# A change to a kernel

A Trainium2 kernel in raw Bass. Each change is traced through the code before it is run; then its result is given, and at the end why.

## The inputs

From the reference program:

~~~python
kernel_name = 'mk_macaron_d1_jaxref_r4_07f131'
~~~

The reference program's inputs, by name, type and shape:

~~~text
L0_attn_x: float32 [4, 1024, 256]
L0_attn_ln1_w: float32 [256]
L0_attn_ln2_w: float32 [256]
L0_attn_wq: float32 [256, 256]
L0_attn_wk: float32 [256, 256]
L0_attn_wv: float32 [256, 256]
L0_attn_wo: float32 [256, 256]
L0_attn_wi: float32 [256, 16]
L0_attn_bi: float32 [16]
L0_attn_wf: float32 [256, 16]
L0_attn_bf: float32 [16]
L0_attn_w_gate: float32 [256, 704]
L0_attn_w_up: float32 [256, 704]
L0_attn_w_down: float32 [704, 256]
L0_ffn_gate_W: float32 [8, 256]
L0_ffn_gate_b: float32 [8]
L0_ffn_wi_W: float32 [1024, 256]
L0_ffn_wi_b: float32 [1024]
L0_ffn_wo_W: float32 [256, 1024]
L0_ffn_wo_b: float32 [256]
L0_ffn_lora_A: float32 [8, 4, 256]
L0_ffn_lora_B: float32 [8, 1024, 4]
~~~

## The kernel

This version passes the check below. Parts that the changes do not touch are left out, as marked.

~~~python
import numpy as np
import concourse.bass as bass
import concourse.mybir as mybir
from concourse.alu_op_type import AluOpType as ALU
P = 128
N_SEQ, SEQ, D = 4, 1024, 256
TILES = 4
BLOCK = TILES * P
BLOCKS = N_SEQ * SEQ // BLOCK
DC = D // P
F = 1024
FT = F // P
E, R = 8, 4
ER = E * R
GW = E + ER
H, HD = 16, 16
HV = HD + 1
HH = P // HD
I = 704
IT = -(-I // P)
KI = D + 2 * H
QUAD = 4
NQ = H // QUAD
# ... lines 24 to 30 left out
class Signal:
    def __init__(self, sem, per, step=1):
        self.sem, self.per, self.step = sem, per, step
    def at(self, run, count):
        value = (run * self.per + count) * self.step
# ... lines 36 to 71 stand in the diff
    with ctx:
        def sb(name, shape, dt=F32):
            return ctx.enter_context(nc.sbuf_tensor(name, shape, dt))
        def sig(name, per=1, step=1):
            return Signal(ctx.enter_context(nc.semaphore(name)), per, step)
        ident = sb("ident", [P, P])
        ident4 = sb("ident4", [P, QUAD * P])
        headmask = sb("headmask", [P, DC * HH * HV])
        headsel = sb("headsel", [H, DC, P])
        prio = sb("prio", [P, TILES, E])
        zeros = sb("zeros", [H, P])
# ... lines 83 to 85 left out
        wi_h, wi_l = pair("wi", [P, DC, F])
        wo_h, wo_l = pair("wo", [P, FT, D])
        wq_h, wq_l = pair("wq", [P, DC, D])
        wkv_h, wkv_l = pair("wkv", [P, DC, KI + D])
        wao_h, wao_l = pair("wao", [P, DC, D])
        wgu_h, wgu_l = pair("wgu", [P, DC, 2 * I])
        wd_h, wd_l = pair("wd", [P, IT, D])
# ... lines 93 to 95 left out
        half_wo_b = sb("half_wo_b", [P, D])
        gate_bias = sb("gate_bias", [P, 2 * H])
        ln1 = sb("ln1", [P, DC])
        ln2 = sb("ln2", [P, DC])
# ... lines 100 to 107 left out
        xT = sb("xT", [P, DC, BLOCK])
        xT_h, xT_l = pair("xT", [P, DC, BLOCK])
# ... lines 110 to 118 left out
        fT = narrow[0:H].rearrange("h (j t) -> h j t", j=TILES)
        fTz = narrow[32:32 + H].rearrange("h (j t) -> h j t", j=TILES)
        u_hi = narrow[2 * ER:LS]
        r_h = sb("r_h", [P, 2, BLOCK], F32R)
        r_l = sb("r_l", [P, 2, BLOCK], F32R)
# ... lines 124 to 129 left out
        hT_h, hT_l = pair("hT", [P, DC, BLOCK])
# ... lines 131 to 140 left out
        decay = sb("decay", [P, TILES * H + DC * TILES])
# ... lines 142 to 152 left out
        yT_h, yT_l = pair("yT", [P, DC, P])
        th, gm = pt[:, 0], pt[:, 1]
        m_h = sb("m_h", [P, 2, BLOCK], F32R)
        m_l = sb("m_l", [P, 2, BLOCK], F32R)
        wo_b = y[:, 0]
        psum = [ctx.enter_context(nc.psum_tensor(f"bank{n}", [P, 512], F32)) for n in range(8)]
        T, U, A = psum[0:2], psum[2:4], psum[4:8]
        parts_d = nc.dram_tensor("parts_scratch", (2, 3, H, HD, BLOCK), BF16).ap()
        f_d = nc.dram_tensor("f_scratch", (TILES, NQ, QUAD * P), F32).ap()
        s_const = sig("const_loaded", 1, 16)
# ... lines 163 to 172 left out
        f_tr, f_x32, f_xh, f_xl = sig("f_tr", DC), sig("f_x32", DC), sig("f_xh", DC), sig("f_xl", DC)
        f_route, f_sel, f_u = sig("f_route"), sig("f_sel", 6), sig("f_u", 3)
        f_uT, f_uh, f_ul = sig("f_uT"), sig("f_uh", 2), sig("f_ul")
        f_up, f_rh, f_rl, f_dn, f_y = sig("f_up", FT), sig("f_rh", FT), sig("f_rl", FT), sig("f_dn", FT), sig("f_y", TILES)
        a_stats, a_mean, a_small = sig("a_stats", 2 * TILES), sig("a_mean", 11), sig("a_small", 7)
        a_pow = sig("a_pow", 3)
        a_z, a_h, a_xc, a_xx = sig("a_z", TILES), sig("a_h", 2 * TILES), sig("a_xc"), sig("a_xx")
        a_tr, a_hh, a_hl = sig("a_tr", 2 * DC), sig("a_hh", 2 * DC), sig("a_hl", 2 * DC)
        a_q, a_q32 = sig("a_q", DC), sig("a_q32", DC)
        a_pa, a_r1, a_pb, a_pc = sig("a_pa", 2 * DC), sig("a_r1", 2 * DC), sig("a_pb", 2 * DC), sig("a_pc", 2 * DC)
        a_kv, a_k32, a_g, a_clip = sig("a_kv", 2 * TILES), sig("a_k32", TILES), sig("a_g", TILES), sig("a_clip", TILES)
        a_i, a_tf, a_v, a_f = sig("a_i", TILES), sig("a_tf", TILES), sig("a_v", TILES), sig("a_f", TILES)
        a_kT, a_fT, a_fTs, a_cum = sig("a_kT", DC), sig("a_fT"), sig("a_fTs", 2), sig("a_cum", TILES)
        a_dT, a_dec = sig("a_dT"), sig("a_dec")
        d_parts = sig("d_parts", 2 * 3 * DC, 16)
# ... lines 188 to 190 left out
        a_D, a_S, a_P, a_wv, a_O = (sig(n, TILES * NQ) for n in ("a_D", "a_S", "a_P", "a_wv", "a_O"))
        a_oi, a_t1, a_o, a_den, a_y = sig("a_oi", TILES), sig("a_t1", TILES), sig("a_o", TILES), sig("a_den", 3 * TILES), sig("a_y", TILES)
        a_state, a_cm, a_cb = sig("a_state", TILES), sig("a_cm", TILES), sig("a_cb", 2 * TILES + 2)
        a_yT, a_yh, a_yl, a_wo, a_x2 = (sig(n, TILES) for n in ("a_yT", "a_yh", "a_yl", "a_wo", "a_x2"))
        a_gu, a_th, a_m1, a_m, a_mh, a_ml, a_md = sig("a_gu", 2 * IT), sig("a_th", IT), sig("a_m1", IT), sig("a_m", IT), sig("a_mh", IT), sig("a_ml", IT), sig("a_md", IT)
# ... lines 196 to 198 left out
        early = [(z, a["wi"][0:P], wi_h[:, 0], wi_l[:, 0]), (xc, a["wi"][P:D], wi_h[:, 1], wi_l[:, 1]),
                 (x_mid, a["lora"], lora_b[0:LS2], None),
                 (hn, woT[:, 0:half_ft], wo_h[:, 0:half_ft], wo_l[:, 0:half_ft]),
                 (q32, woT[:, half_ft:FT], wo_h[:, half_ft:FT], wo_l[:, half_ft:FT])]
        n_early_lo = len(early) + 1
        wgu_in = [(a["wgu"][c * P:(c + 1) * P].unsqueeze(1), wgu_h[:, c:c + 1], wgu_l[:, c:c + 1], ln2[:, c:c + 1], 1.0)
                  for c in range(DC)]
        rows_of = lambda name: a[name].rearrange("(c p) n -> p c n", p=P)
        last_rows = I - (IT - 1) * P
        late = [(rows_of("wq"), wq_h, wq_l, ln1, 1.0), (rows_of("wkv"), wkv_h, wkv_l, ln1, 1.0),
                (rows_of("wao"), wao_h, wao_l, None, 1.0), *wgu_in,
                (a["wd"][0:(IT - 1) * P].rearrange("(c p) n -> p c n", p=P), wd_h[:, 0:IT - 1], wd_l[:, 0:IT - 1], None, 0.5),
                (a["wd"][(IT - 1) * P:I].unsqueeze(1), wd_h[0:last_rows, IT - 1:IT], wd_l[0:last_rows, IT - 1:IT], None, 0.5)]
        def late_stage(n):
            hi = late[n][1]
            rows, c, cols = hi.shape
            return arena[0:rows, n % 2, 0:c * cols].rearrange("p (c n) -> p c n", c=c)
        consts = [(ident[:], a["ident"]), (ident4[:], a["ident4"]), (headmask[:], a["headmask"]),
# ... lines 217 to 221 left out
                  (ln1[:], a["ln1"]), (ln2[:], a["ln2"])]
        def flat(ap):
            return ap.rearrange("p a b -> p (a b)") if len(ap.shape) == 3 else ap
        def held(engine, value):
            return value if isinstance(value, int) else engine.snap(value)
        def ffn1_run(b):
# ... lines 228 to 241 stand in the diff
            play(1, None, 0, 1, 2)
            with engine.Fori(2, BLOCKS) as t:
                play(t, t * 2 - 2, t - 1, t * 2 - 1, t * 2)
            play(BLOCKS, 2 * BLOCKS - 2, BLOCKS - 1, None, 2 * BLOCKS - 1)
            play(BLOCKS + 1, 2 * BLOCKS - 1, None, None, None)
        block = ctx.enter_context(nc.Block())
        @block.sync
        def _(sp):
            def load_x(b):
                sp.dma_start(x_in[:], a["x"][bass.ds(b, 1)].rearrange("a j p d -> p (a j) d")).then_inc(s_xin.sem, 16)
            sp.dma_start(x_in[:], a["x"][0].rearrange("j p d -> p j d")).then_inc(s_xin.sem, 16)
            for n, (stage, src, hi, lo) in enumerate(early):
                dst = stage[0:hi.shape[0]]
                if len(src.shape) == 2:
                    dst = flat(dst)
                sp.dma_start(dst, src).then_inc(s_early[n].sem, 16)
                if n == 0:
                    for to, of in consts:
                        sp.dma_start(to, of).then_inc(s_const.sem, 16)
            for n, (src, hi, lo, _, _) in enumerate(late):
                sp.wait_ge(s_late_lo.sem, s_late_lo.at(0, n - 1))
                sp.dma_start(late_stage(n), src).then_inc(s_late[n % 2].sem, 16)
            def load(run, b, first, k):
                if isinstance(b, int) and b == 0:
                    return
                value = held(sp, f_y.at(ffn1_run(b - 1), TILES))
                sp.wait_ge(s_const.sem, s_const.at(len(consts), 0))
                sp.wait_ge(f_y.sem, value)
                load_x(b)
            def fin(run, b, first, k):
                if not first:
                    value = held(sp, f_y.at(run, TILES))
                    sp.wait_ge(s_const.sem, s_const.at(len(consts), 0))
                    sp.wait_ge(f_y.sem, value)
                    sp.dma_start(out[bass.ds(b, 1)].rearrange("a j p d -> p (a j) d"), x_out[:]).then_inc(s_xout.sem, 16)
            def store_parts(b, u):
                for n, (sem, part) in enumerate(((a_pa, pa), (a_pb, pb), (a_pc, pc))):
                    sp.wait_ge(sem.sem, sem.at(b, DC * (u + 1)))
                    for m in range(DC):
                        sp.dma_start(parts_d[u, n, m * HH:(m + 1) * HH].rearrange("h e t -> (h e) t"), part[:, m]
                                     ).then_inc(d_parts.sem, 16)
            def q(b, m):
                if m == DC - 1:
                    sp.wait_ge(d_stack.sem, d_stack.at(b - 1, 2 * 2 * SLOTS))
                    store_parts(b, 0)
            def load_stack(b, half):
                sp.wait_ge(d_parts.sem, d_parts.at(b, 2 * 3 * DC))
                if half:
                    sp.wait_ge(a_S.sem, a_S.at(b, TILES * NQ // 2))
                else:
                    sp.wait_ge(a_S.sem, a_S.at(b - 1, TILES * NQ))
                for u, (dst, order) in enumerate(((qs, (0, 0, 1, 1, 0, 2)), (ks, (0, 1, 0, 1, 2, 0)))):
                    for slot, n in enumerate(order):
                        src = parts_d[u, n, :, :, half * (BLOCK // 2):(half + 1) * (BLOCK // 2)]
                        sp.dma_start(dst[slot * HD:(slot + 1) * HD], src.rearrange("h e t -> e h t")).then_inc(d_stack.sem, 16)
            def load_f(b, u):
                j, g = divmod(u, NQ)
                value = held(sp, d_f.at(b, NQ))
                sp.wait_ge(s_const.sem, s_const.at(len(consts), 0))
                sp.wait_ge(d_f.sem, value)
                sp.wait_ge(a_P.sem, a_P.at(b, u - NQ + 1))
                sp.wait_ge(a_wv.sem, a_wv.at(b, u - NQ + 1))
                sp.dma_start(dm[:, g], f_d[j, g].partition_broadcast(P)).then_inc(d_fb[g].sem, 16)
            def fT_(b, k):
                store_parts(b, 1)
                sp.wait_ge(a_fTs.sem, a_fTs.at(b, 1))
                for g in range(NQ):
                    sp.wait_ge(d_fb[g].sem, d_fb[g].at(b - 1, TILES))
                for g in range(NQ):
                    sp.dma_start(f_d[:, g].rearrange("j (h t) -> h j t", h=QUAD), fTz[QUAD * g:QUAD * (g + 1)]).then_inc(d_f.sem, 16)
                for u in range(NQ):
                    load_f(b, u)
            def mix(b, u):
                if u + NQ < TILES * NQ:
                    load_f(b, u + NQ)
            schedule(sp, {"f_load": load, "f_fin": fin, "a_q": q, "a_fT": fT_, "a_stack": load_stack, "a_mix": mix})
            sp.wait_ge(s_xout.sem, s_xout.at(BLOCKS, 0))
        @block.gpsimd
        def _(pool):
            nc.gpsimd.memset(minus_half[:], -0.5).then_inc(s_setup.sem, 1)
            def split_late():
                pool.wait_ge(s_const.sem, s_const.at(len(consts), 0))
                pool.wait_ge(s_early_lo.sem, s_early_lo.at(n_early_lo, 0))
                scaled = 0
                for n, (src, hi, lo, factors, const) in enumerate(late):
                    s = late_stage(n)
                    pool.wait_ge(s_late[n % 2].sem, s_late[n % 2].at(n // 2 + 1, 0))
                    if factors is not None:
# ... lines 330 to 333 left out
                    elif const != 1.0:
# ... lines 335 to 340 left out
            def ln(run, b, first, k):
                if isinstance(run, int) and run == 0:
                    pool.wait_ge(s_setup.sem, s_setup.at(n_setup, 0))
                pool.wait_ge(f_var.sem, f_var.at(run, 1))
                nc.gpsimd.tensor_tensor(f_rs[:], f_ve[:], minus_half[:], ALU.pow).then_inc(f_rstd.sem, 1)
                pool.wait_ge(f_xn.sem, f_xn.at(run, TILES))
# ... lines 347 to 352 stand in the diff
                nc.gpsimd.tensor_tensor(a_sm[:, 1], a_sm[:, 0], minus_half[:], ALU.pow).then_inc(a_pow.sem, 1)
                pool.wait_ge(a_small.sem, a_small.at(b, 6))
                nc.gpsimd.tensor_tensor(a_sm[:, 2], a_sm[:, 0], minus_half[:], ALU.pow).then_inc(a_pow.sem, 1)
                nc.gpsimd.tensor_copy(xc[:], x_mid[:]).then_inc(a_xc.sem, 1)
            def split(b, u):
                for m in range(DC):
                    n = DC * u + m
                    pool.wait_ge(a_pb.sem, a_pb.at(b, n + 1))
                    nc.gpsimd.tensor_tensor(pc[:, m], r1[:, m], pb[:, m], ALU.subtract).then_inc(a_pc.sem, 1)
            def mix(b, u):
                j, g = divmod(u, NQ)
                pool.wait_ge(a_D.sem, a_D.at(b, u + 1))
                if j:
                    pool.wait_ge(a_state.sem, a_state.at(b, j))
                else:
                    pool.wait_ge(a_state.sem, a_state.at(b - 1, TILES))
                w = dm[:, g].rearrange("p (h t) -> p h t", h=QUAD)[:, :, P - 1:P].to_broadcast([P, QUAD, HV])
                heads = slice(QUAD * g, QUAD * (g + 1))
                pool.wait_ge(a_v.sem, a_v.at(b, j + 1))
                nc.gpsimd.tensor_tensor(wv[:, heads], vp[:, j, heads], w, ALU.mult).then_inc(a_wv.sem, 1)
            def aln2(b, k):
# ... lines 374 to 376 left out
                nc.gpsimd.tensor_tensor(xc[:], xc[:], z[:], ALU.add).then_inc(a_xx.sem, 1)
            def gu(b, i):
                rows = P if i < IT - 1 else last_rows
                pool.wait_ge(a_mh.sem, a_mh.at(b, i + 1))
                if i > 1:
# ... lines 382 to 388 stand in the diff
            act.wait_ge(s_const.sem, s_const.at(len(consts), 0))
            nc.scalar.mul(half_wo_b[:], wo_b, 0.5).then_inc(s_setup.sem, 1)
            for n, (stage, src, hi, lo) in enumerate(early):
                act.wait_ge(s_early[n].sem, s_early[n].at(1, 0))
                nc.scalar.copy(flat(hi), flat(stage[0:hi.shape[0]])).then_inc(s_early_hi.sem, 1)
                if lo is None:
                    act.wait_ge(s_early_lo.sem, s_early_lo.at(n + 1, 0))
                    nc.scalar.copy(hi[LS:LS + 1], flat(stage[LS:LS + 1])).then_inc(s_early_hi.sem, 1)
# ... lines 397 to 404 stand in the diff
                act.wait_ge(f_uT.sem, f_uT.at(run, 1))
                nc.scalar.copy(u_st[0:2 * ER], T[1][0:2 * ER]).then_inc(f_uh.sem, 1)
                act.wait_ge(f_ul.sem, f_ul.at(run - 1, 1))
                nc.scalar.copy(u_hi.bitcast(F32R), T[1][2 * ER:LS]).then_inc(f_uh.sem, 1)
            def relu(run, b, first, f):
                act.wait_ge(f_up.sem, f_up.at(run, f + 1))
                act.wait_ge(f_dn.sem, f_dn.at(run, f - 1))
                nc.scalar.activation(r_h[:, f % 2], U[f % 2][:], ACT.Relu).then_inc(f_rh.sem, 1)
            def atr(b, k):
                for c in range(DC):
                    act.wait_ge(a_tr.sem, a_tr.at(b, c + 1))
                    act.wait_ge(a_gu.sem, a_gu.at(b - 1, 2 * IT))
                    nc.scalar.copy(hT_h[:, c], A[c][:]).then_inc(a_hh.sem, 1)
            def atr2(b, k):
                for c in range(DC):
                    act.wait_ge(a_tr.sem, a_tr.at(b, DC + c + 1))
                    act.wait_ge(a_kv.sem, a_kv.at(b, 2 * TILES))
                    nc.scalar.copy(hT_h[:, c], A[c][:]).then_inc(a_hh.sem, 1)
            def q(b, m):
                act.wait_ge(a_q.sem, a_q.at(b, m + 1))
                act.wait_ge(a_oi.sem, a_oi.at(b - 1, TILES))
                nc.scalar.copy(q32[:, m], A[2 + m][:]).then_inc(a_q32.sem, 1)
                act.wait_ge(d_parts.sem, d_parts.at(b - 1, 6 * DC))
                nc.scalar.copy(pa[:, m], A[2 + m][:]).then_inc(a_pa.sem, 1)
                second_part(b, m)
            def second_part(b, n):
                act.wait_ge(a_r1.sem, a_r1.at(b, n + 1))
                nc.scalar.copy(pb[:, n % DC], r1[:, n % DC]).then_inc(a_pb.sem, 1)
            def kv(b, j):
# ... lines 434 to 441 left out
            def kT(b, k):
# ... lines 443 to 458 left out
            def yT_(b, j):
# ... lines 460 to 465 left out
            def gu(b, i):
                rows = P if i < IT - 1 else last_rows
# ... lines 468 to 476 left out
        def _(dve):
# ... lines 478 to 507 left out
            def ln(run, b, first, k):
# ... lines 509 to 524 left out
            def tr(run, b, first, k):
                for c in range(DC):
                    dve.wait_ge(f_xh.sem, f_xh.at(run, c + 1))
                    v.tensor_tensor(xT_l[:, c], T[c][:], xT_h[:, c].bitcast(F32), ALU.subtract).then_inc(f_xl.sem, 1)
            def gate(run, b, first, k):
# ... lines 530 to 550 left out
            def lora(run, b, first, k):
# ... lines 552 to 558 left out
            def fin(run, b, first, k):
# ... lines 560 to 567 left out
            def aln(b, k):
# ... lines 569 to 589 left out
                for j in range(TILES):
                    dve.wait_ge(a_z.sem, a_z.at(b, j + 1))
                    v.tensor_scalar(hn[:, j], z[:, j], a_sm[:, 2, j:j + 1], None, ALU.mult).then_inc(a_h.sem, 1)
            def atr(b, k, n=0):
                for c in range(DC):
                    dve.wait_ge(a_hh.sem, a_hh.at(b, n + c + 1))
                    v.tensor_tensor(hT_l[:, c], A[c][:], hT_h[:, c].bitcast(F32), ALU.subtract).then_inc(a_hl.sem, 1)
            def q(b, m):
                dve.wait_ge(a_pa.sem, a_pa.at(b, m + 1))
                dve.wait_ge(a_pc.sem, a_pc.at(b, 0))
                v.tensor_tensor(r1[:, m], A[2 + m][:], pa[:, m], ALU.subtract).then_inc(a_r1.sem, 1)
            def kv(b, j):
                dve.wait_ge(a_k32.sem, a_k32.at(b, j + 1))
                dve.wait_ge(a_tf.sem, a_tf.at(b, 0))
                v.tensor_tensor(g32[:, j], A[0][:, D:D + 2 * H], gate_bias[:], ALU.add).then_inc(a_g.sem, 1)
                dve.wait_ge(a_g.sem, a_g.at(b, j + 1))
                v.tensor_scalar(g32[:, j, 0:H], g32[:, j, 0:H], -10.0, 10.0, ALU.max, ALU.min).then_inc(a_clip.sem, 1)
                dve.wait_ge(a_i.sem, a_i.at(b, j + 1))
                dve.wait_ge(a_kv.sem, a_kv.at(b, 2 * j + 2))
                v.tensor_tensor(vp[:, j, :, 0:HD], A[1][:, 0:D].rearrange("p (h d) -> p h d", h=H),
                                vp[:, j, :, HD:HV].to_broadcast([P, H, HD]), ALU.mult).then_inc(a_v.sem, 1)
                dve.wait_ge(a_tf.sem, a_tf.at(b, j + 1))
                v.tensor_scalar(fg[:, j], fg[:, j], 0.5, 0.5, ALU.mult, ALU.add).then_inc(a_f.sem, 1)
            def kT(b, k):
                for m in range(DC):
                    dve.wait_ge(a_pa.sem, a_pa.at(b, DC + m + 1))
                    dve.wait_ge(a_pc.sem, a_pc.at(b, m + 1))
                    v.tensor_tensor(r1[:, m], A[2 + m][:], pa[:, m], ALU.subtract).then_inc(a_r1.sem, 1)
            def fT_(b, k):
                dve.wait_ge(a_fTs.sem, a_fTs.at(b, 2))
# ... lines 620 to 638 stand in the diff
                dve.wait_ge(a_o.sem, a_o.at(b, j + 1))
                v.tensor_scalar(den[:, 0], o1[:, :, HD], 1.0, None, ALU.max).then_inc(a_den.sem, 1)
                dve.wait_ge(a_den.sem, a_den.at(b, 3 * j + 1))
# ... lines 642 to 645 left out
                if j > 1:
                    dve.wait_ge(a_yT.sem, a_yT.at(b, j - 1))
                else:
# ... lines 649 to 654 stand in the diff
                for m in range(DC):
                    last = TILES * H + m * TILES + j
                    v.scalar_tensor_tensor(cb[:, m], cb[:, m], decay[:, last:last + 1], cm[:, m], ALU.mult, ALU.add
                                           ).then_inc(a_cb.sem, 1)
                dve.wait_ge(a_cb.sem, a_cb.at(b, 2 * j + 2))
                if j == TILES - 1:
                    v.tensor_scalar(flat(cb[:]), flat(cb[:]), keep[:, 0:1], None, ALU.mult).then_inc(a_cb.sem, 1)
                    v.tensor_scalar(keep[:], keep[:], -1.0, 1.0, ALU.mult, ALU.add).then_inc(a_cb.sem, 1)
            def yT_(b, j):
                dve.wait_ge(a_yh.sem, a_yh.at(b, j + 1))
                v.tensor_tensor(flat(yT_l[:]), A[0][:, 0:D], flat(yT_h[:]).bitcast(F32), ALU.subtract).then_inc(a_yl.sem, 1)
            def wo(b, j):
                dve.wait_ge(a_wo.sem, a_wo.at(b, j + 1))
                v.tensor_tensor(z[:, j], A[0][:, D:2 * D], z[:, j], ALU.add).then_inc(a_x2.sem, 1)
            def aln2(b, k):
# ... lines 670 to 676 left out
                v.tensor_tensor(a_mv[:, 2], a_st[:, :, 2], a_st[:, :, 5], ALU.add).then_inc(a_mean.sem, 1)
                dve.wait_ge(a_mean.sem, a_mean.at(b, 8))
                v.tensor_tensor(a_mv[:, 3], a_mv[:, 0], a_mv[:, 1], ALU.add).then_inc(a_mean.sem, 1)
                dve.wait_ge(a_mean.sem, a_mean.at(b, 9))
                v.tensor_scalar(a_mv[:, 5], a_mv[:, 2], 1.0 / D, 1e-6, ALU.mult, ALU.add).then_inc(a_mean.sem, 1)
                dve.wait_ge(a_mean.sem, a_mean.at(b, 11))
                v.scalar_tensor_tensor(a_sm[:, 3], a_mv[:, 3], 0.5, a_mv[:, 5], ALU.mult, ALU.add).then_inc(a_small.sem, 1)
                dve.wait_ge(a_pow.sem, a_pow.at(b, 3))
                dve.wait_ge(a_tr.sem, a_tr.at(b, DC))
                dve.wait_ge(a_pc.sem, a_pc.at(b, 2 * DC))
                for j in range(TILES):
                    v.tensor_scalar(hn[:, j], z[:, j], a_sm[:, 4, j:j + 1], None, ALU.mult).then_inc(a_h.sem, 1)
            def gu(b, i):
                rows = P if i < IT - 1 else last_rows
                dve.wait_ge(a_th.sem, a_th.at(b, i + 1))
                dve.wait_ge(a_ml.sem, a_ml.at(b, i))
                v.scalar_tensor_tensor(gm[:rows], th[:rows], 1.0, A[2][:rows], ALU.add, ALU.mult).then_inc(a_m1.sem, 1)
                dve.wait_ge(a_m1.sem, a_m1.at(b, i + 1))
                dve.wait_ge(a_gu.sem, a_gu.at(b, 2 * i + 2))
                v.tensor_tensor(gm[:rows], A[3][:rows], gm[:rows], ALU.mult).then_inc(a_m.sem, 1)
            def mfin(b, k):
                dve.wait_ge(a_md.sem, a_md.at(b, IT))
                dve.wait_ge(a_xx.sem, a_xx.at(b, 1))
                dve.wait_ge(s_xout.sem, s_xout.at(b, 0))
                for j in range(TILES):
                    v.tensor_tensor(x_out[:, j], A[j // 2][:, (j % 2) * D:(j % 2 + 1) * D], xc[:, j], ALU.add
                                    ).then_inc(a_x3.sem, 1)
            dve.wait_ge(s_setup.sem, s_setup.at(n_setup, 0))
# ... lines 705 to 756 stand in the diff
                    pe.wait_ge(f_ul.sem, f_ul.at(run, 1))
# ... lines 758 to 768 stand in the diff
                else:
# ... lines 770 to 787 stand in the diff
                for n, (lo_col, hi_col) in enumerate(((0, KI), (KI, KI + D))):
                    if n:
# ... lines 790 to 811 stand in the diff
                pe.wait_ge(a_cum.sem, value)
# ... lines 813 to 822 stand in the diff
                if u < 2:
                    pe.wait_ge(a_r1.sem, a_r1.at(b, 2 * DC))
                else:
                    pe.wait_ge(a_P.sem, a_P.at(b, u - 1))
                t = slice((j % 2) * P, (j % 2 + 1) * P)
# ... lines 828 to 834 stand in the diff
                if u == 0:
                    pe.wait_ge(a_fTs.sem, a_fTs.at(b, 2))
                elif g == 0:
                    pe.wait_ge(a_x2.sem, a_x2.at(b, j))
                for n in range(QUAD):
# ... lines 840 to 846 stand in the diff
                pe.wait_ge(a_cb.sem, a_cb.at(b, 2 * j))
# ... lines 848 to 874 stand in the diff
                    pe.wait_ge(a_P.sem, a_P.at(b, TILES * NQ))
# ... lines 876 to 898 stand in the diff
    g = {name: np.asarray(v) for name, v in inputs.items()}
    att = lambda name: g["L0_attn_" + name]
    ffn = lambda name: g["L0_ffn_" + name]
    cat = np.concatenate
    lora = ffn("lora_B").transpose(0, 2, 1).reshape(ER, F)
    bias = ffn("wi_b")[None]
    head = np.arange(P) // HD
    arrays = {
        "x": att("x").reshape(BLOCKS, TILES, P, D),
        "wi": ffn("wi_W").T, "wo": ffn("wo_W").T,
        "lora": cat([lora, lora, lora, bias, bias]),
        "wq": att("wq"), "wkv": cat([att("wk"), att("wi"), att("wf"), att("wv")], axis=1), "wao": att("wo"),
        "wgu": cat([att("w_gate"), att("w_up")], axis=1), "wd": att("w_down"),
        "route_w": cat([ffn("gate_W"), ffn("lora_A").reshape(ER, D)]).T,
        "route_b": ffn("gate_b"), "wo_b": ffn("wo_b"), "gate_bias": cat([att("bi"), att("bf")]),
        "ln1": att("ln1_w").reshape(DC, P).T, "ln2": att("ln2_w").reshape(DC, P).T,
        "ident": np.eye(P, dtype=np.float32), "ident4": np.tile(np.eye(P, dtype=np.float32), (1, QUAD)),
        "headmask": np.tile(np.repeat(head[:, None] == np.arange(HH), HV, axis=1), (1, DC)).astype(np.float32),
        "headsel": np.stack([np.arange(H)[:, None] == head + m * HH for m in range(DC)], axis=1).astype(np.float32),
# ... lines 918 to 922 left out
    out = nc.dram_tensor("out", (BLOCKS, TILES, P, D), F32, kind="ExternalOutput").ap()
# ... lines 924 to 926 left out
~~~

## The check

Each version is built for the chip and then run in the instruction-level simulator with its race detector on. The run must end, and the outputs must be finite and agree with the reference within bounds. A version can fail by a data race, a semaphore race, a deadlock, NaN or inf, wrong values, a read of memory that it has not written, or a refusal by the build. The simulator fills memory that was never written with NaN and refuses most reads of bytes that still belong to an earlier tile.

## Change 1, to the kernel above

~~~diff
--- before.py
+++ after.py
@@ -36,36 +36,27 @@
         return max(value, 0) if isinstance(value, int) else value
 def iteration(ffn2, att, ffn1, ffn2_next):
     present = {"2": ffn2, "a": att, "1": ffn1, "n": ffn2_next}
-    steps = ["1 load", "2 tr", "a ln", "2 gate", "a tr", "2 up 0", "a q 0", "2 lora", "a q 1", "2 up 1", "2 act 0",
-             "a kv 0", "2 act 1", "2 down 0", "2 up 2", "a kv 1", "2 act 2", "2 down 1", "2 up 3", "a kv 2", "2 act 3",
-             "2 down 2", "2 up 4", "a kv 3", "2 act 4", "2 down 3", "a kT", "a fT", "2 up 5", "1 ln", "2 act 5",
-             "a decay", "a stack 0", "2 down 4", "2 up 6", "2 act 6", "2 down 5", "2 up 7", "2 act 7", "2 down 6",
-             "2 down 7", "2 fin", "1 tr"]
-    steps += ["1 gate", "1 up 0", "1 lora", "1 up 1"]
-    for j in range(TILES):
-        u = NQ * j
-        steps += [f"a score {u}", f"a score {u + 1}"]
-        if j:
-            steps += [f"a yT {j - 1}", f"1 act {j}", f"a wo {j - 1}", f"1 down {j}"]
-        else:
-            steps += [f"1 act {j}", f"1 down {j}"]
-        steps += [f"a mix {u}", f"a score {u + 2}", f"a mix {u + 1}", f"a score {u + 3}", f"a mix {u + 2}",
-                  f"1 up {j + 2}", f"a mix {u + 3}", f"a carry {j}"]
-        if j == 1:
-            steps += ["a stack 1"]
-    steps += [f"1 act {TILES}", f"a yT {TILES - 1}", f"1 down {TILES}", f"a wo {TILES - 1}", "1 act 5", "a ln2",
-              "1 up 6", "1 down 5", "1 act 6", "a tr2"]
-    for i in range(IT):
-        steps += [f"a gu {i}"]
-        if i == 0:
-            steps += ["1 up 7", "1 act 7"]
-        if i:
-            steps += [f"a mdown {i - 1}"]
-    steps += ["1 down 6", f"a mdown {IT - 1}", "a mfin", "n ln", "1 down 7", "1 fin"]
-    for text in steps:
-        stage, step, *k = text.split()
-        if present[stage]:
-            yield stage, step, int(k[0]) if k else 0
+    order = """
+        1 load; 2 tr; 2 up 0; 2 up 1 & 2 gate; a ln; 2 lora; 2 act 0; 2 up 2; 2 act 1; 2 down 0; 2 up 3; 2 act 2; a tr; 2 down 1;
+        2 up 4; 2 act 3; a q 0; 2 down 2; a q 1; 2 act 4; a kv 0; 2 down 3; 2 up 5; a kv 1; 2 act 5; 2 down 4; a kv 2;
+        2 up 6; a kv 3; 2 act 6; 2 down 5; a kT; a fT; 2 up 7; a decay; 2 act 7; a stack 0; 1 ln; 2 down 6; a scan 0; a scan 1;
+        2 down 7; 2 fin; 1 tr; a scan 2; a scan 3; a carry 0; 1 up 0; a score 0; a score 1; 1 up 1 & 1 gate;
+        a mix 0 & 1 lora; a score 2; 1 act 0; a mix 1 & 1 up 2; a score 3; a mix 2 & 1 act 1; a state 0;
+        a mix 3 & 1 down 0; a scan 4; a sum 0; a score 4; a score 5; 1 up 3; a yT 0; a carry 1; a scan 5; 1 act 2; 1 down 1;
+        a wo 0; a scan 6; 1 up 4;
+        a mix 4 & 1 act 3; a score 6; a mix 5 & 1 down 2; a score 7; a stack 1; a scan 7; a mix 6; a mix 7; a state 1; a sum 1;
+        a scan 8; a score 8; a score 9; 1 up 5; a yT 1; a carry 2; a scan 9; 1 act 4; 1 down 3; a wo 1;
+        a scan 10; a mix 8; a score 10; a mix 9 & 1 down 4; a score 11; a scan 11; a mix 10; a mix 11; a state 2; a sum 2;
+        a scan 12; a score 12; a score 13; a scan 13; 1 up 6; a yT 2; a carry 3; 1 act 5; 1 down 5; a wo 2;
+        a mix 12; a scan 14; a score 14; a mix 13 & 1 up 7; a scan 15; a score 15; a mix 14 & 1 act 6; a mix 15; a state 3; a sum 3;
+        1 down 6; a yT 3; 1 act 7; a wo 3; a ln2; 1 down 7; 1 fin; a tr2;
+        a gu 0; a gu 1; a mdown 0; a gu 2; a mdown 1; a gu 3; a mdown 2; a gu 4; a mdown 3; a gu 5; a mdown 4;
+        a mdown 5; a mfin; n ln"""
+    for group in order.split(";"):
+        steps = [step.split() for step in group.split("&")]
+        steps = [(stage, name, int(k[0]) if k else 0) for stage, name, *k in steps if present[stage]]
+        if steps:
+            yield steps
 def build(nc, a, out):
     from contextlib import ExitStack
     ctx = ExitStack()
@@ -228,14 +219,15 @@
             return 0 if isinstance(b, int) and b == 0 else b * 2 - 1
         def schedule(engine, steps):
             def play(t, run2, att, run1, run_next):
-                for stage, step, k in iteration(run2 is not None, att is not None, run1 is not None, run_next is not None):
-                    f = steps.get(("a_" if stage == "a" else "f_") + step)
-                    if f and stage == "a":
-                        f(att, k)
-                    elif f:
-                        f(*{"1": (run1, t, True), "2": (run2, t - 2, False), "n": (run_next, t - 1, False)}[stage], k)
-                    if t is first and step == "ln" and "setup" in steps:
+                runs = {"1": (run1, t, True), "2": (run2, t - 2, False), "n": (run_next, t - 1, False), "a": (att,)}
+                for group in iteration(run2 is not None, att is not None, run1 is not None, run_next is not None):
+                    named = [(steps.get(("a_" if stage == "a" else "f_") + name), stage, k) for stage, name, k in group]
+                    running = [step(*runs[stage], k) for step, stage, k in named if step]
+                    while running:
+                        running = [step for step in running if step is not None and next(step, ended) is not ended]
+                    if t is first and group[0][1] == "ln" and "setup" in steps:
                         steps["setup"]()
+            ended = object()
             first = 0
             play(first, None, None, 0, None)
             first = None
@@ -347,6 +339,13 @@
                 x = x_in if first else x_out
                 bias = half_wo_b[:].unsqueeze(1).to_broadcast([P, TILES, D])
                 nc.gpsimd.tensor_tensor(x[:], x[:], bias, ALU.add).then_inc(f_xb.sem, 1)
+            def tr(run, b, first, k):
+                pool.wait_ge(f_route.sem, f_route.at(run - 1, 1))
+                for c in range(DC):
+                    pool.wait_ge(f_xh.sem, f_xh.at(run, c + 1))
+                    pool.wait_ge(f_xl.sem, f_xl.at(run, c + 1))
+                    nc.gpsimd.tensor_tensor(xT[:, c], xT_h[:, c].bitcast(F32), xT_l[:, c].bitcast(F32), ALU.add
+                                            ).then_inc(f_x32.sem, 1)
             def aln(b, k):
                 pool.wait_ge(a_x3.sem, a_x3.at(b - 1, TILES))
                 pool.wait_ge(a_small.sem, a_small.at(b, 1))
@@ -382,7 +381,7 @@
                     pool.wait_ge(a_md.sem, a_md.at(b, i - 1))
                 nc.gpsimd.tensor_tensor(m_l[:rows, i % 2], gm[:rows], m_h[:rows, i % 2].bitcast(F32), ALU.subtract
                                         ).then_inc(a_ml.sem, 1)
-            schedule(pool, {"setup": split_late, "f_ln": ln, "a_ln": aln, "a_q": lambda b, m: split(b, 0) if m else None,
+            schedule(pool, {"setup": split_late, "f_ln": ln, "f_tr": tr, "a_ln": aln, "a_q": lambda b, m: split(b, 0) if m else None,
                             "a_kT": lambda b, k: split(b, 1), "a_mix": mix, "a_ln2": aln2, "a_gu": gu})
         @block.scalar
         def _(act):
@@ -397,8 +396,6 @@
             def tr(run, b, first, k):
                 for c in range(DC):
                     act.wait_ge(f_tr.sem, f_tr.at(run, c + 1))
-                    act.wait_ge(f_route.sem, f_route.at(run - 1, 1))
-                    nc.scalar.copy(xT[:, c], T[c][:]).then_inc(f_x32.sem, 1)
                     act.wait_ge(f_up.sem, f_up.at(run - 1, FT))
                     nc.scalar.copy(xT_h[:, c], T[c][:]).then_inc(f_xh.sem, 1)
             def lora(run, b, first, k):
@@ -620,19 +617,22 @@
                 dve.wait_ge(a_dT.sem, a_dT.at(b, 0))
                 for j in range(TILES):
                     v.tensor_tensor_scan(cumT[:, j], fT[:, j], zeros[:], 1.0, ALU.mult, ALU.add).then_inc(a_cum.sem, 1)
-            def score(b, u):
+            def scan(b, u):
                 j, g = divmod(u, NQ)
                 dve.wait_ge(d_fb[g].sem, d_fb[g].at(b, j + 1))
                 v.tensor_tensor_scan(dm[:, g], dm[:, g], ident4[:], 0.0, ALU.mult, ALU.add).then_inc(a_D.sem, 1)
+            def score(b, u):
+                g = u % NQ
                 dve.wait_ge(a_D.sem, a_D.at(b, u + 1))
                 dve.wait_ge(a_S.sem, a_S.at(b, u + 1))
                 dve.wait_ge(a_O.sem, a_O.at(b, u - 1))
                 v.tensor_tensor(pt[:, u % 2], A[2 + u % 2][:], dm[:, g], ALU.mult).then_inc(a_P.sem, 1)
+            heads = lambda bank: bank[:, 0:H * HV].rearrange("p (h d) -> p h d", h=H)
             def carry(b, j):
-                heads = lambda bank: bank[:, 0:H * HV].rearrange("p (h d) -> p h d", h=H)
                 dve.wait_ge(a_oi.sem, a_oi.at(b, j + 1))
                 cum = decay[:, j * H:(j + 1) * H].unsqueeze(2).to_broadcast([P, H, HV])
                 v.tensor_tensor(o1[:], heads(A[1]), cum, ALU.mult).then_inc(a_t1.sem, 1)
+            def sum_(b, j):
                 dve.wait_ge(a_t1.sem, a_t1.at(b, j + 1))
                 dve.wait_ge(a_O.sem, a_O.at(b, NQ * (j + 1)))
                 v.tensor_tensor(o1[:], heads(A[0]), o1[:], ALU.add).then_inc(a_o.sem, 1)
@@ -649,6 +649,7 @@
                     dve.wait_ge(a_yT.sem, a_yT.at(b, 0))
                 v.tensor_tensor(y[:, j % 2].rearrange("p (h d) -> p h d", h=H), o1[:, :, 0:HD],
                                 den[:, 2].unsqueeze(2).to_broadcast([P, H, HD]), ALU.mult).then_inc(a_y.sem, 1)
+            def state(b, j):
                 dve.wait_ge(a_state.sem, a_state.at(b, j + 1))
                 v.tensor_tensor(flat(cm[:]), A[1][:, 0:DC * HH * HV], headmask[:], ALU.mult).then_inc(a_cm.sem, 1)
                 dve.wait_ge(a_cm.sem, a_cm.at(b, j + 1))
@@ -705,52 +706,62 @@
             dve.wait_ge(s_const.sem, s_const.at(len(consts), 0))
             schedule(dve, {"setup": split_early, "f_ln": ln, "f_tr": tr, "f_gate": gate, "f_lora": lora, "f_act": relu,
                            "f_fin": fin, "a_ln": aln, "a_tr": atr, "a_q": q, "a_kv": kv, "a_kT": kT, "a_fT": fT_,
-                           "a_score": score, "a_carry": carry, "a_yT": yT_, "a_wo": wo, "a_ln2": aln2,
+                           "a_scan": scan, "a_score": score, "a_carry": carry, "a_sum": sum_, "a_state": state, "a_yT": yT_,
+                           "a_wo": wo, "a_ln2": aln2,
                            "a_tr2": lambda b, k: atr(b, k, DC), "a_gu": gu, "a_mfin": mfin})
         @block.tensor
         def _(pe):
             def product(dst, left, right, first=True, last=True, **more):
                 (lh, ll), (rh, rl) = left, right
                 nc.tensor.matmul(dst, lh, rh, start=first, stop=False, **more)
+                yield
                 nc.tensor.matmul(dst, ll, rh, start=False, stop=False, **more)
+                yield
                 return nc.tensor.matmul(dst, lh, rl, start=False, stop=last, **more)
-            def tiles(j, width=D):
-                return slice((j % 2) * width, (j % 2 + 1) * width)
+            def tiles(j):
+                return slice((j % 2) * D, (j % 2 + 1) * D)
             def tr(run, b, first, k):
                 pe.wait_ge(f_y.sem, f_y.at(run - 1, TILES))
                 for c in range(DC):
                     for j in range(TILES):
                         pe.wait_ge(f_xn.sem, f_xn.at(run, j + 1))
                         done = nc.tensor.transpose(T[c][:, j * P:(j + 1) * P], xn[:, j, c * P:(c + 1) * P], ident[:])
-                    done.then_inc(f_tr.sem, 1)
+                        if j == TILES - 1:
+                            done.then_inc(f_tr.sem, 1)
+                        yield
             def gate(run, b, first, k):
                 pe.wait_ge(f_x32.sem, f_x32.at(run, DC))
-                pe.wait_ge(f_xl.sem, f_xl.at(run, DC))
                 for j in range(TILES):
                     for c in range(DC):
                         done = nc.tensor.matmul(T[0][:, j * GW:(j + 1) * GW], xT[:, c, j * P:(j + 1) * P], route_w[:, c],
                                                 start=c == 0, stop=c == DC - 1)
-                done.then_inc(f_route.sem, 1)
+                        if j == TILES - 1 and c == DC - 1:
+                            done.then_inc(f_route.sem, 1)
+                        yield
             def up(run, b, first, f):
                 if isinstance(run, int) and run == 0 and f == 0:
                     pe.wait_ge(s_early_hi.sem, s_early_hi.at(len(early) + 1, 0))
                     pe.wait_ge(s_early_lo.sem, s_early_lo.at(n_early_lo, 0))
-                pe.wait_ge(f_xl.sem, f_xl.at(run, DC))
                 pe.wait_ge(f_rl.sem, f_rl.at(run, f - 1))
                 cols = slice(f * P, (f + 1) * P)
                 for c in range(DC):
-                    product(U[f % 2][:], (wi_h[:, c, cols], wi_l[:, c, cols]), (xT_h[:, c], xT_l[:, c]), c == 0, False)
+                    pe.wait_ge(f_xl.sem, f_xl.at(run, c + 1))
+                    yield from product(U[f % 2][:], (wi_h[:, c, cols], wi_l[:, c, cols]), (xT_h[:, c], xT_l[:, c]), c == 0, False)
+                    yield
             def lora(run, b, first, k):
                 pe.wait_ge(f_u.sem, f_u.at(run, 3))
                 pe.wait_ge(f_xl.sem, f_xl.at(run, DC))
                 for j in range(TILES):
                     done = nc.tensor.transpose(T[1][0:LS, j * P:(j + 1) * P], flat(u_rep[:, j]), ident[:])
-                done.then_inc(f_uT.sem, 1)
+                    if j == TILES - 1:
+                        done.then_inc(f_uT.sem, 1)
+                    yield
             def act_(run, b, first, f):
                 pe.wait_ge(f_ul.sem, f_ul.at(run, 1))
                 pe.wait_ge(f_uh.sem, f_uh.at(run, 1))
                 nc.tensor.matmul(U[f % 2][:], lora_b[0:LS2, f * P:(f + 1) * P], u_st[0:LS2], start=False, stop=True
                                  ).then_inc(f_up.sem, 1)
+                yield
             def down(run, b, first, f):
                 if f == 0:
                     pe.wait_ge(f_u.sem, f_u.at(run, 3))
@@ -758,11 +769,12 @@
                 pe.wait_ge(f_rl.sem, f_rl.at(run, f + 1))
                 for j in range(TILES):
                     t = slice(j * P, (j + 1) * P)
-                    done = product(T[j // 2][:, tiles(j)], (r_h[:, f % 2, t], r_l[:, f % 2, t]), (wo_h[:, f], wo_l[:, f]),
-                                   f == 0 and j % 2 == 0, f == FT - 1, skip_group_check=True)
-                done.then_inc(f_dn.sem, 1)
+                    done = yield from product(T[j // 2][:, tiles(j)], (r_h[:, f % 2, t], r_l[:, f % 2, t]), (wo_h[:, f], wo_l[:, f]),
+                                              f == 0 and j % 2 == 0, f == FT - 1, skip_group_check=True)
+                    if j == TILES - 1:
+                        done.then_inc(f_dn.sem, 1)
+                    yield
             def atr(b, k, n=0):
-                pe.wait_ge(a_h.sem, a_h.at(b, TILES * (2 if n else 1)))
                 if n:
                     pe.wait_ge(a_x2.sem, a_x2.at(b, TILES))
                     pe.wait_ge(a_cb.sem, a_cb.at(b, 2 * TILES))
@@ -770,18 +782,23 @@
                     pe.wait_ge(a_x3.sem, a_x3.at(b - 1, TILES))
                 for c in range(DC):
                     for j in range(TILES):
+                        pe.wait_ge(a_h.sem, a_h.at(b, TILES * (2 if n else 1)))
                         done = nc.tensor.transpose(A[c][:, j * P:(j + 1) * P], hn[:, j, c * P:(c + 1) * P], ident[:])
-                    done.then_inc(a_tr.sem, 1)
+                        if j == TILES - 1:
+                            done.then_inc(a_tr.sem, 1)
+                        yield
             def q(b, m):
                 if isinstance(b, int) and b == 0 and m == 0:
                     pe.wait_ge(s_late_lo.sem, s_late_lo.at(len(late), 0))
-                pe.wait_ge(a_hl.sem, a_hl.at(b, DC))
                 pe.wait_ge(a_m.sem, a_m.at(b - 1, IT))
                 cols = slice(m * P, (m + 1) * P)
                 for c in range(DC):
-                    done = product(A[2 + m][:], (wq_h[:, c, cols], wq_l[:, c, cols]), (hT_h[:, c], hT_l[:, c]),
-                                   c == 0, c == DC - 1)
-                done.then_inc(a_q.sem, 1)
+                    pe.wait_ge(a_hl.sem, a_hl.at(b, c + 1))
+                    done = yield from product(A[2 + m][:], (wq_h[:, c, cols], wq_l[:, c, cols]), (hT_h[:, c], hT_l[:, c]),
+                                              c == 0, c == DC - 1)
+                    if c == DC - 1:
+                        done.then_inc(a_q.sem, 1)
+                    yield
             def kv(b, j):
                 pe.wait_ge(a_g.sem, a_g.at(b, j))
                 t = slice(j * P, (j + 1) * P)
@@ -790,22 +807,28 @@
                         pe.wait_ge(a_v.sem, a_v.at(b, j))
                         pe.wait_ge(a_hl.sem, a_hl.at(b, DC))
                     for c in range(DC):
-                        done = product(A[n][:, 0:hi_col - lo_col], (hT_h[:, c, t], hT_l[:, c, t]),
-                                       (wkv_h[:, c, lo_col:hi_col], wkv_l[:, c, lo_col:hi_col]), c == 0, c == DC - 1)
-                    done.then_inc(a_kv.sem, 1)
+                        done = yield from product(A[n][:, 0:hi_col - lo_col], (hT_h[:, c, t], hT_l[:, c, t]),
+                                                  (wkv_h[:, c, lo_col:hi_col], wkv_l[:, c, lo_col:hi_col]), c == 0, c == DC - 1)
+                        if c == DC - 1:
+                            done.then_inc(a_kv.sem, 1)
+                        yield
             def kT(b, k):
                 pe.wait_ge(a_k32.sem, a_k32.at(b, TILES))
                 for m in range(DC):
                     pe.wait_ge(a_r1.sem, a_r1.at(b, m + 1))
                     for j in range(TILES):
                         done = nc.tensor.transpose(A[2 + m][:, j * P:(j + 1) * P], k32[:, j, m * P:(m + 1) * P], ident[:])
-                    done.then_inc(a_kT.sem, 1)
+                        if j == TILES - 1:
+                            done.then_inc(a_kT.sem, 1)
+                        yield
             def fT_(b, k):
                 pe.wait_ge(a_f.sem, a_f.at(b, TILES))
                 pe.wait_ge(a_g.sem, a_g.at(b, TILES))
                 for j in range(TILES):
                     done = nc.tensor.transpose(A[0][0:H, j * P:(j + 1) * P], fg[:, j], ident[:])
-                done.then_inc(a_fT.sem, 1)
+                    if j == TILES - 1:
+                        done.then_inc(a_fT.sem, 1)
+                    yield
             def dec(b, k):
                 value = held(pe, a_cum.at(b, TILES))
                 pe.wait_ge(s_const.sem, s_const.at(len(consts), 0))
@@ -813,10 +836,13 @@
                 pe.wait_ge(a_v.sem, a_v.at(b, TILES))
                 for j in range(TILES):
                     nc.tensor.transpose(A[1][:, j * H:(j + 1) * H], cumT[:, j], ident[0:H, 0:H])
+                    yield
                 for m in range(DC):
                     at = TILES * H + m * TILES
                     done = nc.tensor.matmul(A[1][:, at:at + TILES], headsel[:, m], cumT[:, :, P - 1], start=True, stop=True)
-                done.then_inc(a_dT.sem, 1)
+                    if m == DC - 1:
+                        done.then_inc(a_dT.sem, 1)
+                    yield
             def score(b, u):
                 j, g = divmod(u, NQ)
                 pe.wait_ge(d_stack.sem, d_stack.at(b, 2 * SLOTS * (j // 2 + 1)))
@@ -828,7 +854,9 @@
                 for n in range(QUAD):
                     h = QUAD * g + n
                     done = nc.tensor.matmul(A[2 + u % 2][:, n * P:(n + 1) * P], ks[:, h, t], qs[:, h, t], start=True, stop=True)
-                done.then_inc(a_S.sem, 1)
+                    if n == QUAD - 1:
+                        done.then_inc(a_S.sem, 1)
+                    yield
             def mix(b, u):
                 j, g = divmod(u, NQ)
                 pe.wait_ge(a_P.sem, a_P.at(b, u + 1))
@@ -840,7 +868,9 @@
                     h = QUAD * g + n
                     done = nc.tensor.matmul(A[0][:, h * HV:(h + 1) * HV], pt[:, u % 2, n * P:(n + 1) * P], vp[:, j, h],
                                             start=True, stop=True)
-                done.then_inc(a_O.sem, 1)
+                    if n == QUAD - 1:
+                        done.then_inc(a_O.sem, 1)
+                    yield
             def carry(b, j):
                 if j == 0:
                     pe.wait_ge(a_dec.sem, a_dec.at(b, 1))
@@ -848,27 +878,35 @@
                 t = slice(j * P, (j + 1) * P)
                 for m in range(DC):
                     done = nc.tensor.matmul(A[1][:, m * HH * HV:(m + 1) * HH * HV], q32[:, m, t], cb[:, m], start=True, stop=True)
-                done.then_inc(a_oi.sem, 1)
+                    if m == DC - 1:
+                        done.then_inc(a_oi.sem, 1)
+                    yield
+            def state(b, j):
                 pe.wait_ge(a_t1.sem, a_t1.at(b, j + 1))
                 pe.wait_ge(a_wv.sem, a_wv.at(b, NQ * (j + 1)))
                 for m in range(DC):
                     done = nc.tensor.matmul(A[1][:, m * HH * HV:(m + 1) * HH * HV], k32[:, j, m * P:(m + 1) * P],
                                             flat(wv[:, m * HH:(m + 1) * HH]), start=True, stop=True)
-                done.then_inc(a_state.sem, 1)
+                    if m == DC - 1:
+                        done.then_inc(a_state.sem, 1)
+                    yield
             def yT_(b, j):
                 pe.wait_ge(a_y.sem, a_y.at(b, j + 1))
                 pe.wait_ge(a_o.sem, a_o.at(b, j + 1))
                 for c in range(DC):
                     done = nc.tensor.transpose(A[0][:, c * P:(c + 1) * P], y[:, j % 2, c * P:(c + 1) * P], ident[:])
-                done.then_inc(a_yT.sem, 1)
+                    if c == DC - 1:
+                        done.then_inc(a_yT.sem, 1)
+                    yield
             def wo(b, j):
                 pe.wait_ge(a_yl.sem, a_yl.at(b, j + 1))
                 for c in range(DC):
-                    done = product(A[0][:, D:2 * D], (yT_h[:, c], yT_l[:, c]), (wao_h[:, c], wao_l[:, c]), c == 0, c == DC - 1)
-                done.then_inc(a_wo.sem, 1)
+                    done = yield from product(A[0][:, D:2 * D], (yT_h[:, c], yT_l[:, c]), (wao_h[:, c], wao_l[:, c]), c == 0, c == DC - 1)
+                    if c == DC - 1:
+                        done.then_inc(a_wo.sem, 1)
+                    yield
             def gu(b, i):
                 rows = P if i < IT - 1 else last_rows
-                pe.wait_ge(a_hl.sem, a_hl.at(b, 2 * DC))
                 if i:
                     pe.wait_ge(a_m.sem, a_m.at(b, i))
                 else:
@@ -876,23 +914,29 @@
                 for n in range(2):
                     cols = slice(n * I + i * P, n * I + i * P + rows)
                     for c in range(DC):
-                        done = product(A[2 + n][:rows], (wgu_h[:, c, cols], wgu_l[:, c, cols]), (hT_h[:, c], hT_l[:, c]),
-                                       c == 0, c == DC - 1)
-                    done.then_inc(a_gu.sem, 1)
+                        pe.wait_ge(a_hl.sem, a_hl.at(b, DC + c + 1))
+                        done = yield from product(A[2 + n][:rows], (wgu_h[:, c, cols], wgu_l[:, c, cols]), (hT_h[:, c], hT_l[:, c]),
+                                                  c == 0, c == DC - 1)
+                        if c == DC - 1:
+                            done.then_inc(a_gu.sem, 1)
+                        yield
             def mdown(b, i):
                 rows = P if i < IT - 1 else last_rows
                 pe.wait_ge(a_ml.sem, a_ml.at(b, i + 1))
                 for j in range(TILES):
                     t = slice(j * P, (j + 1) * P)
-                    done = product(A[j // 2][:, tiles(j)], (m_h[:rows, i % 2, t], m_l[:rows, i % 2, t]),
-                                   (wd_h[:rows, i], wd_l[:rows, i]), i == 0 and j % 2 == 0, i == IT - 1, skip_group_check=True)
-                done.then_inc(a_md.sem, 1)
+                    done = yield from product(A[j // 2][:, tiles(j)], (m_h[:rows, i % 2, t], m_l[:rows, i % 2, t]),
+                                              (wd_h[:rows, i], wd_l[:rows, i]), i == 0 and j % 2 == 0, i == IT - 1,
+                                              skip_group_check=True)
+                    if j == TILES - 1:
+                        done.then_inc(a_md.sem, 1)
+                    yield
             pe.wait_ge(s_const.sem, s_const.at(len(consts), 0))
             pe.wait_ge(s_setup.sem, s_setup.at(n_setup, 0))
             schedule(pe, {"f_tr": tr, "f_gate": gate, "f_up": up, "f_lora": lora, "f_act": act_, "f_down": down,
                           "a_tr": atr, "a_q": q, "a_kv": kv, "a_kT": kT, "a_fT": fT_, "a_decay": dec, "a_score": score,
-                          "a_mix": mix, "a_carry": carry, "a_yT": yT_, "a_wo": wo, "a_tr2": lambda b, k: atr(b, k, DC),
-                          "a_gu": gu, "a_mdown": mdown})
+                          "a_mix": mix, "a_carry": carry, "a_state": state, "a_yT": yT_, "a_wo": wo,
+                          "a_tr2": lambda b, k: atr(b, k, DC), "a_gu": gu, "a_mdown": mdown})
 def kernel(**inputs):
     from concourse import bacc
     from concourse.bass_utils import run_bass_kernel_spmd
~~~

### Trace

1. Hunks in order.
- `iteration`: a new step list, with `scan`, `sum` and `state` split out; groups joined by `&`.
- `schedule`: steps may be generators, advanced round-robin.
- Pool: a new `tr` writes `xT` from `xT_h + xT_l` and increments `f_x32`; ACT loses its copy into `xT` and the `f_route` wait.
- DVE: `score` becomes `scan` (`dm`, `a_D`) and `score` (`pt`, `a_P`); `carry` becomes `carry` (`o1`), `sum_` (`o1`, `den`, `y`) and `state` (`cm`, `cb`).
- PE: every step yields per matmul; `gate` drops its `f_xl` wait; `up`, `q` and `gu` wait per `c`; `carry` and `state` separate, both on `A[1]`.

2. Does the round-robin driver run each step fully and once? Non-PE steps issue in the comprehension and return None, and `step is not None` drops them. A PE generator yields None, which is not `ended`, so it stays until exhausted. `product` is a generator whose third matmul is returned; each caller uses `yield from`, and each `then_inc` sits behind a last-trip test (`j == TILES - 1`, `c == DC - 1`). The increment counts are unchanged: `a_gu` 2 per `gu`, `a_kv` 2 per `kv`, `f_dn` 1 per `down`. `ended` is bound before the first `play`. `setup` fires after "1 ln" in play 0, the only ln group left there.

3. Pool's `tr` operands: SBUF only, float32 views of both parts, so GpSimd is legal. RAW: it waits `f_xh` and `f_xl` at c + 1. WAR on `xT`: `f_route.at(run - 1, 1)`. Can ACT overwrite `xT_h` for the next run while Pool still reads? ACT waits `f_up.at(run - 1, FT)`; `act_` waits `f_ul`, which descends from `f_uT`, `f_u` and `f_route`, and PE `gate` waited `f_x32` at DC. That closes it. The sum restores x to within the rounding of the low part, the same split that feeds `up`.

4. `gate` starts on `T[0]` without its `f_xl` wait. Could DVE or ACT still be reading `T[0]` or `T[1]`? `f_x32` at DC comes only after Pool saw both `f_xh` and both `f_xl`, so both readers are done before PE writes.

5. In play 0 Pool runs `split_late` before its new `tr`. Is there a cycle? Its visible waits are `s_const`, `s_early_lo` and `s_late`. Early parts come from DVE and ACT code not behind `f_x32`, and SP issues the late loads before its `schedule`. Lines 330-340 are left out; the visible waits give a delay, not a cycle.

6. FFN order. `up f` waits `f_rl` at f - 1, so act f-2 must precede it; relu f waits `f_dn` at f - 1, so down f-2 must complete before relu f. Run "1": act 0 before up 2, act 1 before up 3, down 0 before act 2, act 2 before up 4, down 1 before act 3, down 2 before act 4, act 5 before up 7, down 4 before act 6, down 5 before act 7. Run "2" gives the same: down 0 before act 2, act 3 before up 5, down 4 before act 6. No inversion.

7. Interleaved accumulation. The Trainium skill says a first matmul clears bits over its whole bank on the quadrants it touches, so groups open together that both clear them need different banks or quadrants. "up 1 & gate" is `U[1]` with `T[0]`; "mix 3 & down 0" is `A[0]` with `T[0:2]`; "mix 0 & lora" is `A[0]` with `T[1]`; "mix 13 & up 7" is `A[0]` with `U[1]`; "mix 2 & act 1" is `A[0]` with `U[1]`. No pair shares a bank.

8. `scan` and `dm`. Scans appear in order 0..15, so `a_D` at u + 1 still names scan u. Refill u waits `a_P` and `a_wv` at u - 3, covering both readers of the old slot. scan 4 stands after mix 0, scan 7 after mix 3, scan 10 after mix 6, scan 15 after mix 11, so SP has issued each load. "stack 1" waits `a_S` 8 and follows score 7; score 8 follows it.

9. Scores and `pt`. DVE score u waits `a_O` at u - 1, so mix u-2 must come first: mix 0 before score 2, mix 3 before score 5, mix 5 before score 7, mix 9 before score 11, mix 13 before score 15. From u = 2, PE score u waits `a_P` at u - 1, so the bank `A[2 + u % 2]` is free.

10. "a state 0" stands before "a mix 3", while PE `state` waits `a_wv` at 4. Does this hang? That count comes from Pool's mix 3, which waits `a_D` 4 (scan 3, already placed), `a_state.at(b - 1, TILES)` and `a_v`. None needs PE mix 3, so Pool passes and PE proceeds. `a_t1` 1 is from carry 0, also earlier. DVE's state 0 then gets `a_state` 1. States 1, 2 and 3 follow mixes 7, 11 and 15.

11. `A[1]` and `cb`. carry 0 follows the `a_dec` wait; state j overwrites after `a_t1` at j + 1; carry j+1 waits `a_cb` at 2(j + 1), whose increments follow `a_cm`, the last read of the bank. DVE's write of `cb` waits `a_state`, issued by PE after carry j in program order, and the skill says matmuls complete in that order. The next block's carry 0 waits `a_cb.at(b, 0)`, 10 per block, matching 2 * TILES + 2. `q32` is behind the `a_r1` waits in `kT`.

12. `o1`, `A[0]` and `y`. sum j adds after `a_t1` and `a_O` at 4(j + 1). carry j+1 rewrites `o1` after yT j on DVE, which waited `a_yh`, behind `a_y`, so the reader has finished. mix 4j waits `a_x2` at j, and wo 0, 1, 2 precede mixes 4, 8, 12. sum 2 needs `a_yT` 1, and yT 0 is earlier.

13. The late part. "1 fin" now precedes tr2 and mfin; its DVE body, lines 560-567, is left out. `x_mid` has one printed reader, Pool's copy in `aln`, far earlier. gu i needs mdown i-2: gu 2 follows mdown 0 and gu 5 follows mdown 3. mdown overwrites `A[0:2]` after gu waited `a_hl` at 2 * DC. n ln follows mfin.

14. The moved PE waits. `up` and `q` wait per chunk before the matmul that reads that chunk; kv's `A[0]` is free since q's c = 1 waited `a_hl` at DC. `atr` waits `a_h` before each transpose.

15. Forecast: no printed line yields a cycle or an unordered access. The riskiest new access is Pool's write of `xT` with `gate` relying on `f_x32` alone, closed by Pool's own `f_xl` wait; next is state 0 ahead of mix 3, closed by Pool's independence. What remains is in unseen lines such as `fin`. A pass is expected.

Verdict before the run: it passes the check (chance of passing: 86 in 100).

### Result

The version deadlocked.

~~~text
DeadlockException: Deadlock detected!
simulate(): machine quiescent with 17 timeline(s) still parked — deadlock:
  Core 0: DVE waits for an instruction of its own.
  The program has branches, so an instruction said to be still to come may never run.
  Core 0: DVE is stuck at I-2148 (EventSemaphore, just before kernel.py:629): a_D (Sem175) is 5 and must be >= 6. DVE I-2155 (TensorScalarPtr, kernel.py:623) would add 1, but comes 4 instructions after this wait, on the same engine; 42 more instructions would add to it.
  Core 0: SP is stuck at I-176 (EventSemaphore, just before kernel.py:296): a_P (Sem177) is 5 and must be >= 6. DVE I-2149 (TensorTensor, kernel.py:629) would add 1, but comes 1 instruction after I-2148, where DVE is stuck; 42 more instructions would add to it.
  Core 0: PE is stuck at I-4245 (Matmult, kernel.py:716): a_yl (Sem190) is 0 and must be >= 1. DVE I-2151 (TensorTensor, kernel.py:666) would add 1
~~~

## Trying a fix

DVE is stuck in `score` (kernel.py:629): `a_D` is 5 and must be >= 6. `score(b, 5)` waits `a_D.at(b, 6)`, but scans 0 to 4 give only five increments. The change's list puts "a scan 5" after "a score 5", "a yT 0" and "a carry 1" on the same in-order engine. SP's wait for `a_P` >= 6 is load 9, issued at mix 5; PE's wait for `a_yl` is wo 0, its line cut after "would add 1". Both need DVE. The old `score` held both halves; the split lost that order. Scans 7, 9, 11 and 13 also stand behind their scores. Each scan must precede its score, after mix u-4 has issued its load. Moving list entries supplies that; dropping the wait would expose `dm`.

~~~diff
--- before.py
+++ after.py
@@ -43,10 +43,10 @@
         2 down 7; 2 fin; 1 tr; a scan 2; a scan 3; a carry 0; 1 up 0; a score 0; a score 1; 1 up 1 & 1 gate;
         a mix 0 & 1 lora; a score 2; 1 act 0; a mix 1 & 1 up 2; a score 3; a mix 2 & 1 act 1; a state 0;
-        a mix 3 & 1 down 0; a scan 4; a sum 0; a score 4; a score 5; 1 up 3; a yT 0; a carry 1; a scan 5; 1 act 2; 1 down 1;
+        a mix 3 & 1 down 0; a scan 4; a sum 0; a score 4; a scan 5; a score 5; 1 up 3; a yT 0; a carry 1; 1 act 2; 1 down 1;
         a wo 0; a scan 6; 1 up 4;
-        a mix 4 & 1 act 3; a score 6; a mix 5 & 1 down 2; a score 7; a stack 1; a scan 7; a mix 6; a mix 7; a state 1; a sum 1;
-        a scan 8; a score 8; a score 9; 1 up 5; a yT 1; a carry 2; a scan 9; 1 act 4; 1 down 3; a wo 1;
-        a scan 10; a mix 8; a score 10; a mix 9 & 1 down 4; a score 11; a scan 11; a mix 10; a mix 11; a state 2; a sum 2;
-        a scan 12; a score 12; a score 13; a scan 13; 1 up 6; a yT 2; a carry 3; 1 act 5; 1 down 5; a wo 2;
+        a mix 4 & 1 act 3; a score 6; a mix 5 & 1 down 2; a scan 7; a score 7; a stack 1; a mix 6; a mix 7; a state 1; a sum 1;
+        a scan 8; a score 8; a scan 9; a score 9; 1 up 5; a yT 1; a carry 2; 1 act 4; 1 down 3; a wo 1;
+        a scan 10; a mix 8; a score 10; a mix 9 & 1 down 4; a scan 11; a score 11; a mix 10; a mix 11; a state 2; a sum 2;
+        a scan 12; a score 12; a scan 13; a score 13; 1 up 6; a yT 2; a carry 3; 1 act 5; 1 down 5; a wo 2;
         a mix 12; a scan 14; a score 14; a mix 13 & 1 up 7; a scan 15; a score 15; a mix 14 & 1 act 6; a mix 15; a state 3; a sum 3;
         1 down 6; a yT 3; 1 act 7; a wo 3; a ln2; 1 down 7; 1 fin; a tr2;
~~~

Every scan now precedes its own score, and scans stay in order 0 to 15, so `a_D` still names them. Loads 5, 7, 9, 11 and 13 are issued at mixes 1, 3, 5, 7 and 9, all earlier, and need only `a_P` and `a_wv` up to those mixes. No count or buffer changes. The remaining risk is a second fault later in the attention, in the interleaved run "2" or in left-out lines such as `fin`, which the early stop hid. Chance of passing: 83 in 100.

The patched version passed the check.

The pass bears out the cause and cures the fault: no wait is dropped or loosened, and the split and the interleaving stay. Given up is the later place of five scans, behind their scores. Moves 7, 9, 11 and 13 were not tested alone, and the patched version was not run on a chip. The forecast's "need only `a_P` and `a_wv`" is false: `load_f` also waits for `s_const` and `d_f`.

## Why change 1 failed

The deciding rule is from the code and the Trainium skill's page on PSUM: VectorE's queue is strict FIFO, so a wait cannot be met by a later instruction of the same engine. In the passing kernel one `score` function issued the scan and then waited for it, so this inversion was impossible. Splitting it left the order to the string. A chip would hang too (not run).

The trace in hindsight. Step 8 stopped short at a sentence that is true: "Scans appear in order 0..15, so `a_D` at u + 1 still names scan u." It showed which scan the count names, and then compared scans only with mixes and loads. It never checked that scan u stands before score u. Step 9 compared scores only on `a_O` and `a_P`, and passed over `dve.wait_ge(a_D.sem, a_D.at(b, u + 1))`, the first wait in DVE's `score`.

Walking the DVE entries alone would have shown it. Step 15's "no printed line yields a cycle" falls with that.

Step 10 stands: DVE had already passed state 0 when it stopped, and the patched version keeps state 0 ahead of mix 3 and passes. Step 13's "one printed reader" of `x_mid` is a miscount without effect here: ACT's early copies also read `x_mid`, as the stage of `lora`, before the schedule begins.

To carry over. When one step of an in-order engine is split into a producer and a waiting consumer placed by a hand-written schedule, list that engine's entries alone and check for every index that the producer comes first, for each wait in the consumer.
